# A change to a kernel

A Trainium2 kernel in raw Bass. Each change is traced through the code before it is run; then its result is given, and at the end why.

## The inputs

The reference program's inputs, by name, type and shape:

~~~text
L0_attn_hidden_states: float32 [4, 512, 128]
L0_attn_Wq: float32 [128, 128]
L0_attn_bq: float32 [128]
L0_attn_Wk: float32 [128, 128]
L0_attn_bk: float32 [128]
L0_attn_Wv: float32 [128, 128]
L0_attn_bv: float32 [128]
L0_attn_Wo: float32 [128, 128]
L0_attn_bo: float32 [128]
L0_ffn_Ws1: float32 [128, 512]
L0_ffn_bs1: float32 [512]
L0_ffn_Ws2: float32 [256, 128]
L0_ffn_bs2: float32 [128]
L0_ffn_We1: float32 [12, 128, 768]
L0_ffn_be1: float32 [12, 768]
L0_ffn_We2: float32 [12, 384, 128]
L0_ffn_be2: float32 [12, 128]
L0_ffn_Wr: float32 [128, 12]
L0_ffn_br: float32 [12]
L1_attn_W_in: float32 [128, 684]
L1_attn_W_out: float32 [256, 128]
L1_attn_dt_bias: float32 [4]
L1_attn_D_param: float32 [4]
L1_attn_Bn_g: float32 [64]
L1_attn_Bn_b: float32 [64]
L1_attn_Cn_g: float32 [64]
L1_attn_Cn_b: float32 [64]
L1_ffn_router_w: float32 [128, 8]
L1_ffn_w1: float32 [8, 128, 512]
L1_ffn_b1: float32 [8, 512]
L1_ffn_w2: float32 [8, 512, 128]
L1_ffn_b2: float32 [8, 128]
L1_ffn_gamma: float32 [8, 128]
L1_ffn_beta: float32 [8, 128]
~~~

## The kernel

This version passes the check below. Parts that the changes do not touch are left out, as marked.

~~~python
import concourse.bass as bass
from concourse import mybir
from contextlib import ExitStack
import math
FP32 = mybir.dt.float32
BF16 = mybir.dt.bfloat16
I32 = mybir.dt.int32
ALU = mybir.AluOpType
ACT = mybir.ActivationFunctionType
AX = mybir.AxisListType.X
P = 128
D = 128
BATCH, SEQ = 4, 512
TOK = BATCH * SEQ
TILES = TOK // P
TPB = SEQ // P
HEADS, HD = 16, 8
HALF = 64
# ... lines 19 to 21 left out
QK_ROWS = HD * len(Q_PARTS)
MAX_PARTS = 3
ROUND_MAGIC = 12582912.0
class Semaphores:
    def __init__(self, nc):
        self.nc, self.all = nc, []
    def new(self, name):
        self.all.append(self.nc.alloc_semaphore(name=name))
        return self.all[-1]
# ... lines 31 to 33 left out
class Signal:
    def __init__(self, ctx, nc, name):
        self.sem = ctx.new(name)
# ... lines 37 to 41 left out
class Chain:
    def __init__(self, ctx, nc, eng, name):
        self.eng, self.sem, self.n = eng, ctx.new(name), 0
# ... lines 45 to 57 left out
def stage_begin(nc, m, ctx, A):
    done = Signal(ctx, nc, "constants_done")
    filled = Signal(ctx, nc, "constants_filled")
    sem = ctx.new("loads")
# ... lines 62 to 64 left out
    with nc.Block() as block:
# ... lines 66 to 95 left out
        def _(dve):
            ones(nc.vector.memset(m["krep"][:, :, :, :], 1.0))
            split_biases(nc.vector, dve, m, 0, Chain(ctx, nc, dve, "bias0_chain"), *bias)
            ones(nc.vector.memset(m["Vext"][:, :, :, :], 1.0))
            dve.wait_ge(ones.sem, 2)
        @block.sync
        def _(sp):
            n = 0
            load_biases(sp, m, A["L0_ffn_be1"], A["L0_ffn_be2"], bias[0])
            def load(dst, src):
                nonlocal n
                sp.dma_start(dst, src).then_inc(sem, 16)
                n += 1
            load(m["X"][:, :, :], A["L0_attn_hidden_states"].rearrange("b (c p) d -> p (b c) d", p=P))
            for i, w in enumerate(("Wq", "Wk", "Wv", "Wo")):
                load(m["Wraw"][:, i * D:(i + 1) * D], A["L0_attn_" + w])
            load(m["bqk"][:, 0:1], A["L0_attn_bq"].rearrange("(p o) -> p o", o=1))
            load(m["bqk"][:, 1:2], A["L0_attn_bk"].rearrange("(p o) -> p o", o=1))
            def row(dst, src):
                load(dst, src.rearrange("(o n) -> o n", o=1).to_broadcast([P, src.shape[0]]))
            row(m["bv"][:, :], A["L0_attn_bv"])
            row(m["bo"][:, :], A["L0_attn_bo"])
            place_biases(sp, m, 0, *bias)
            load_shared0(sp, A, m, m["shared0"])
            sp.wait_ge(sem, 16 * n)
def load_shared0(eng, A, m, sem):
    def load(dst, src):
        eng.dma_start(dst, src).then_inc(sem, 16)
    def row(dst, src):
        load(dst, src.rearrange("(o n) -> o n", o=1).to_broadcast([P, src.shape[0]]))
# ... lines 126 to 133 left out
def bias_signals(nc, ctx, l):
    return ctx.new(f"bias{l}_loaded"), Signal(ctx, nc, f"bias{l}_split"), ctx.new(f"bias{l}_moved"), Signal(ctx, nc, f"bias{l}_zeroed")
def split_biases(v, dve, m, l, link, loaded, split, moved, zeroed):
    zeroed(v.memset(m["bias3"][l][:, :], 0.0))
    dve.wait_ge(loaded, 32)
# ... lines 139 to 143 left out
def load_biases(sp, m, b_up, b_down, loaded):
    sp.dma_start(m["b1rows"][:, :], b_up.rearrange("e (c p) -> (e c) p", p=P)).then_inc(loaded, 16)
    sp.dma_start(m["be"][:, :], b_down).then_inc(loaded, 16)
def place_biases(sp, m, l, loaded, split, moved, zeroed):
    sp.wait_ge(zeroed.sem, 1)
    for k in range(3):
        sp.wait_ge(split.sem, k + 1)
        sp.dma_start(m["bias3"][l][k:k + 1, :].rearrange("o (e w) -> o e w", e=m["be"].shape[0]),
                     m["be_parts"][:, k, :]).then_inc(moved, 16)
    sp.wait_ge(moved, 16 * 3)
def stage_project(nc, m, ctx):
    def sg(name):
        return Signal(ctx, nc, "proj_" + name)
    wT_ps, wT_sb, xT_ps, xT_sb = sg("wT_ps"), sg("wT_sb"), sg("xT_ps"), sg("xT_sb")
# ... lines 158 to 163 stand in the diff
        @block.tensor
        def _(pe):
            for i in range(4):
                last = nc.tensor.transpose(bank(7)[:, i * D:(i + 1) * D], m["Wraw"][:, i * D:(i + 1) * D], m["ident"][:, :])
            wT_ps(last)
            for b in range(BATCH):
                if b >= 2:
                    pe.wait_ge(xT_sb.sem, b - 1)
                for c in range(TPB):
                    last = nc.tensor.transpose(bank(b % 2)[:, c * P:(c + 1) * P], m["X"][:, b * TPB + c, :], m["ident"][:, :])
# ... lines 174 to 177 left out
                xT = m["XT"][:, b * SEQ:(b + 1) * SEQ]
                if b >= 1:
                    pe.wait_ge(q_read.sem, b)
                q_ps(nc.tensor.matmul(bank(2), lhsT=m["WT"][:, 0:D], rhs=xT, start=True, stop=True))
                if b >= 1:
                    pe.wait_ge(k_read.sem, b)
                k_ps(nc.tensor.matmul(bank(3), lhsT=m["WT"][:, D:2 * D], rhs=xT, start=True, stop=True))
                if b >= 1:
                    pe.wait_ge(v_sb.sem, 3 * b)
                for w in range(5):
                    lo, hi = max(0, P * w - HALF), min(SEQ, P * w + HALF)
                    out = (bank(4)[0:HALF, 384:512] if w == 0 else bank(5)[0:HALF, 0:P] if w == 4
                           else bank(4)[:, (w - 1) * P:w * P])
                    last = nc.tensor.matmul(out, lhsT=xT[:, lo:hi], rhs=m["WT"][:, 2 * D:3 * D], start=True, stop=True)
                v_ps(last)
        @block.scalar
        def _(act):
            act.wait_ge(wT_ps.sem, 1)
            wT_sb(nc.scalar.copy(m["WT"][:, :], bank(7)))
            for b in range(BATCH):
                act.wait_ge(xT_ps.sem, b + 1)
                xT_sb(nc.scalar.copy(m["XT"][:, b * SEQ:(b + 1) * SEQ], bank(b % 2)))
        @block.vector
        def _(dve):
            v = nc.vector
            link = Chain(ctx, nc, dve, "proj_chain")
            for b in range(BATCH):
                tok = slice(b * SEQ, (b + 1) * SEQ)
                for i, (ps, read, bk, parts) in enumerate(((q_ps, q_read, 2, m["q3"]), (k_ps, k_read, 3, m["k3"]))):
                    dve.wait_ge(ps.sem, b + 1)
                    if b >= 2:
                        dve.wait_ge(spilled[b - 2], 32)
# ... lines 210 to 219 left out
                def take(dst, src, n):
                    for i in range(n):
                        last = v.tensor_tensor(dst(i), src(i), bv[0:dst(i).shape[0]], ALU.add)
                    v_sb(last)
                def hd(ap):
                    return ap.rearrange("p (h d) -> p h d", h=HEADS)
# ... lines 226 to 231 stand in the diff
                for i, parts in enumerate((m["q3"], m["k3"])):
                    sp.wait_ge(qk_split.sem, 2 * b + i + 1)
                    sp.dma_start(m["qk_dram"][i, b].rearrange("k p t -> p k t"), parts[:, b % 2, :, :]).then_inc(spilled[b], 16)
                if b == 0:
                    sp.wait_ge(spilled[0], 32)
                    replicate(sp, m, 0, m["replicated"][0])
            for b in range(1, BATCH):
                sp.wait_ge(spilled[b], 32)
            sp.wait_ge(m["replicated"][0], REP_INC)
REP_DMAS = 2 * len(Q_PARTS) * 2
REP_INC = 16 * REP_DMAS
def replicate(sp, m, b, sem):
    for i, (dst, which) in enumerate(((m["qrep"], Q_PARTS), (m["krep"], K_PARTS))):
        for odd in range(2):
            for r, part in enumerate(which):
                src = m["qk_dram"][i, b, part].rearrange("(g o d) t -> o d g t", o=2, d=HD)[odd]
                p0 = HALF * odd + HD * r
                sp.dma_start(dst[p0:p0 + HD, b % 3, :, :], src).then_inc(sem, 16)
def stage_attention(nc, m, ctx, A):
    def sg(name):
        return Signal(ctx, nc, "att_" + name)
    s_ps, s_max, m_split, mT_ps, mT_sb = sg("s_ps"), sg("s_max"), sg("m_split"), sg("mT_ps"), sg("mT_sb")
    t_ps, exped, masked, o_ps, oT_sb = sg("t_ps"), sg("exped"), sg("masked"), sg("o_ps"), sg("oT_sb")
    oq_ps, ctx_sb, cT_ps, cT_sb, w_ps = sg("oq_ps"), sg("ctx_sb"), sg("cT_ps"), sg("cT_sb"), sg("w_ps")
# ... lines 256 to 261 stand in the diff
    MAXES = TPB * QUADS
    PROBS = WINDOWS * QUADS
    units = [("max", 0, i) for i in range(MAXES)]
# ... lines 265 to 269 left out
    number = {u: i for i, u in enumerate(units)}
# ... lines 271 to 283 left out
    with nc.Block() as block:
        @block.tensor
        def _(pe):
            def free(unit):
                i = number[unit]
                if i >= 3:
                    kind, b, k = units[i - 3]
                    if kind == "max":
# ... lines 292 to 294 left out
            def maxima(b, i):
# ... lines 296 to 305 left out
                for g in range(2):
                    for o in range(2):
                        rows = slice(HALF * o, HALF * o + QK_ROWS)
                        last = nc.tensor.matmul(out[:, o, g], lhsT=m["qrep"][rows, b % 3, 2 * q + g, j * P:(j + 1) * P],
                                                rhs=m["krep"][rows, b % 3, 2 * q + g, k0 + c0:k0 + c1],
# ... lines 311 to 321 left out
            def scores_t(b, i):
# ... lines 323 to 326 left out
                if quad == 0 and w <= TPB - 1:
                    pe.wait_ge(placed[b][w], 16 * 2 * MAX_PARTS)
                free(("prob", b, i))
                out = pair_of_banks(("prob", b, i))
                for g in range(2):
                    for o in range(2):
                        rows = slice(HALF * o, HALF * o + QK_ROWS + MAX_PARTS)
# ... lines 334 to 354 left out
            def by_query(n):
# ... lines 356 to 359 left out
                shared = max_t_before(b, j)
                if shared:
                    pe.wait_ge(mT_sb.sem, shared)
# ... lines 363 to 371 left out
                cT_ps(nc.tensor.transpose(bank(7)[:, 0:P], m["ctx"][:, n % 2, :], m["ident"][:, :]))
# ... lines 373 to 439 left out
                ctx_sb(v.tensor_tensor(m["ctx"][:, n % 2, :].rearrange("p (h d) -> p h d", h=HEADS), o[:, :, 0:HD],
                                       bcast_last(m["rden"][:, :], HD), ALU.mult))
# ... lines 442 to 471 left out
        def _(act):
# ... lines 473 to 483 left out
            def max_rows(n):
                act.wait_ge(mT_ps.sem, n + 1)
                b, j = divmod(n, TPB)
                if b >= 2:
                    act.wait_ge(placed[b - 2][j], 16 * 2 * MAX_PARTS)
# ... lines 489 to 519 left out
        def _(pool):
            for b in range(BATCH):
                for w in range(WINDOWS):
                    keys = HALF if w in (0, 4) else P
                    n = b * WINDOWS + w
                    for quad in range(QUADS):
                        pool.wait_ge(exped.sem, n * QUADS + quad + 1)
                        t = m["PT"][0:keys, n % 3, 4 * quad:4 * quad + 4, :]
                        if w >= 1:
                            last = nc.gpsimd.affine_select(out=t[:, :, 0:P], in_=t[:, :, 0:P], compare_op=ALU.is_ge, fill=0.0,
                                                           base=0, pattern=[[0, 4], [1, P]], channel_multiplier=-1)
                        if w <= 3:
                            last = nc.gpsimd.affine_select(out=t[:, :, P:2 * P], in_=t[:, :, P:2 * P], compare_op=ALU.is_ge,
                                                           fill=0.0, base=HALF if w == 0 else 0,
                                                           pattern=[[0, 4], [-1, P]], channel_multiplier=1)
                        masked(last)
        @block.sync
        def _(sp):
            def place(b, j):
                sp.wait_ge(mT_sb.sem, b * TPB + j + 1)
                for o in range(2):
                    for part in range(MAX_PARTS):
                        p = HALF * o + QK_ROWS + part
                        row = HEADS * part + o
                        sp.dma_start(m["qrep"][p:p + 1, b % 3, :, j * P:(j + 1) * P],
                                     m["m3"][row:row + HEADS - 1:2, b % 2, j * P:(j + 1) * P]).then_inc(placed[b][j], 16)
# ... lines 546 to 552 left out
                    sp.dma_start(m["W1x"][:, e, 0:768], A["L0_ffn_We1"][e]).then_inc(weights, 16)
            sp.wait_ge(t_ps.sem, PROBS)
            replicate(sp, m, 3, m["replicated"][3])
# ... lines 556 to 565 stand in the diff
    stored = ctx.new(name + "_stored")
    with nc.Block() as block:
        @block.vector
        def _(dve):
            v = nc.vector
            for n in range(TILES):
                cent(v.bn_stats(m["bn"][:, n, :], m["R"][:, n, :]))
            for n in range(TILES):
                dve.wait_ge(cent.sem, n + 1)
                last = cent(v.bn_aggr(m["mv"][:, n, :], m["bn"][:, n, :]))
            dve.wait_ge(cent.sem, 2 * TILES)
            stats(v.tensor_scalar(m["std"][:, :], m["mv"][:, :, 1], 1e-5, None, ALU.add))
            dve.wait_ge(rooted.sem, 1)
            stats(v.reciprocal(m["rstd"][:, :], m["root"][:, :]))
            dve.wait_ge(stats.sem, 2)
            for n in range(TILES):
                done(v.tensor_scalar(m["X"][:, n, :], m["R"][:, n, :], m["mv"][:, n, 0:1], m["rstd"][:, n:n + 1], ALU.subtract, ALU.mult))
        @block.scalar
        def _(act):
            act.wait_ge(stats.sem, 1)
            rooted(nc.scalar.activation(m["root"][:, :], m["std"][:, :], ACT.Sqrt))
        @block.sync
        def _(sp):
            if out_dram is not None:
                o = out_dram.rearrange("b (c p) d -> p (b c) d", p=P)
                for q in range(4):
                    sp.wait_ge(done.sem, 4 * (q + 1))
                    sp.dma_start(o[:, 4 * q:4 * q + 4, :], m["X"][:, 4 * q:4 * q + 4, :]).then_inc(stored, 16)
                sp.wait_ge(stored, 64)
            else:
                sp.wait_ge(done.sem, TILES)
def transpose_x(nc, pe, m, x_ps, x_sb, banks):
    for q in range(TILES // 4):
        if q >= 2:
            pe.wait_ge(x_sb.sem, q - 1)
        for c in range(4):
            last = nc.tensor.transpose(m["bank"](banks[q % 2])[:, c * P:(c + 1) * P], m["X"][:, 4 * q + c, :], m["ident"][:, :])
        x_ps(last)
def copy_xt(nc, act, m, x_ps, x_sb, banks):
    for q in range(TILES // 4):
        act.wait_ge(x_ps.sem, q + 1)
        x_sb(nc.scalar.copy(m["XT"][:, q * 512:(q + 1) * 512], m["bank"](banks[q % 2])))
def stage_router(nc, m, ctx, layer, E, tau, NT, Wr, br, shared):
    def sg(name):
        return Signal(ctx, nc, f"route{layer}_" + name)
# ... lines 611 to 617 stand in the diff
    bank = m["bank"]
    def shared_up(dve, v, q):
        for c in range(2):
            dve.wait_ge(h_act.sem, 2 * q + c + 1)
            dve.wait_ge(h_ps.sem, 4 * q + 3 + c)
            if q >= 1:
                dve.wait_ge(y_ps.sem, q)
            h_sb(v.scalar_tensor_tensor(m["sh_act"][:, c, :], bank(4 + c), m["bs1"][:, c:c + 1], m["sh_gate"][:, c, :],
                                        ALU.add, ALU.mult))
# ... lines 627 to 630 left out
    with nc.Block() as block:
        @block.tensor
        def _(pe):
            transpose_x(nc, pe, m, x_ps, x_sb, (0, 1))
            if layer == 1:
                pe.wait_ge(m["load1"], m["load1_n"])
            for n in range(TILES):
                pe.wait_ge(x_sb.sem, n // 4 + 1)
                last = nc.tensor.matmul(bank(2)[:, n * E:(n + 1) * E], lhsT=m["XT"][:, n * P:(n + 1) * P], rhs=Wr[:, :],
                                        start=True, stop=True)
            l_ps(last)
            def inverse():
                pe.wait_ge(slots.sem, 1)
                for i in range(KN):
                    last = nc.tensor.matmul(bank(3)[:, 0:3 * NT], lhsT=m["lo_hot"][:, i, :],
                                            rhs=m["hi_hot"][:, i, :, 0:NT], start=i == 0, stop=i == KN - 1)
                i_ps(last)
            if not shared:
# ... lines 649 to 651 left out
                for k in range(2):
                    for n in range(TILES):
# ... lines 654 to 656 left out
                        last = nc.tensor.transpose(bank(4 + g % 4)[0:E, n % 4 * P:(n % 4 + 1) * P],
                                                   m["rt"][3 + k][:, n * E:(n + 1) * E], m["ident"][:, :])
                        if n % 4 == 3:
                            oh_T(last)
                inverse()
            else:
                for q in range(4):
                    for c in (2, 3, 0, 1):
# ... lines 665 to 669 left out
                        h_ps(nc.tensor.matmul(bank(4 + c), lhsT=m["Ws1"][:, c * P:(c + 1) * P],
                                              rhs=m["XT"][:, q * 512:(q + 1) * 512], start=True, stop=True))
                    if q == 0:
                        pe.wait_ge(picked.sem, 1)
                        nc.tensor.matmul(bank(2)[:, 0:TILES * E], lhsT=m["tri_strict"][:, :], rhs=m["rt"][1][:, 0:TILES * E],
# ... lines 675 to 680 stand in the diff
                        if n >= 4:
                            pe.wait_ge(y_sb.sem, n // 4)
                        for k in range(2):
                            last = nc.tensor.matmul(bank(q % 2)[:, c * P:(c + 1) * P],
# ... lines 685 to 692 stand in the diff
            if layer == 1:
                for g in range(8):
                    act.wait_ge(oh_T.sem, g + 1)
                    ohT_sb(nc.scalar.copy(m["ohT"][:, g * 512:(g + 1) * 512], bank(4 + g % 4)[0:E, :]))
            if shared:
                for q in range(4):
                    for c in (2, 3):
                        act.wait_ge(h_ps.sem, 4 * q + c - 1)
                        if q >= 1:
                            act.wait_ge(h_sb.sem, 2 * (q - 1) + c - 1)
                        h_act(nc.scalar.activation(m["sh_gate"][:, c - 2, :], bank(4 + c), ACT.Gelu, bias=m["bs1"][:, c:c + 1]))
            act.wait_ge(gap.sem, 1)
            gexp(nc.scalar.activation(m["gexp"][:, :], m["gap"][:, :], ACT.Exp, scale=1.0 / tau))
        @block.vector
        def _(dve):
            v = nc.vector
            link = Chain(ctx, nc, dve, f"route{layer}_chain")
# ... lines 710 to 715 left out
            for k, oh in enumerate((OH1, OH2)):
# ... lines 717 to 720 left out
                link(v.tensor_reduce(m["first"][:, :], VAL, AX, ALU.min))
                link(v.tensor_tensor(oh, VAL, bcast_last(m["first"][:, :], E), ALU.is_equal))
                if k == 0:
# ... lines 724 to 731 stand in the diff
            link(v.memset(OFF[:, 0, :], 0.0))
            for n in range(1, TILES):
                link(v.tensor_tensor(OFF[:, n, :], OFF[:, n - 1, :], tot[:, n - 1, :], ALU.add))
# ... lines 735 to 741 left out
            link(v.tensor_scalar(m["base"][:, 0:E], m["start"][:, 0:E], float(P), None, ALU.mult))
            link(v.tensor_tensor(OFF, OFF, bcast_mid(m["base"][:, 0:E], TILES), ALU.add))
            link(v.tensor_tensor(OFF, OFF, cum, ALU.add))
            for k, oh in enumerate((OH1, OH2)):
# ... lines 746 to 761 stand in the diff
            link(v.tensor_scalar(m["eidf"][0:1, 0:NT], m["eidf"][0:1, 0:NT], 1.0, None, ALU.subtract))
            link(v.tensor_copy(m["eid"][0:1, 0:NT], m["eidf"][0:1, 0:NT]))
            dve.wait_ge(i_ps.sem, 1)
            used, number, row = (bank(3)[:, i * NT:(i + 1) * NT] for i in range(3))
# ... lines 766 to 774 stand in the diff
            link(v.tensor_copy(m["dest"][:, 0:NT], dst))
            if shared:
                for q in range(4):
                    if q >= 1:
                        shared_up(dve, v, q)
                    dve.wait_ge(y_ps.sem, q + 1)
                    dst = m["R"][:, 4 * q:4 * q + 4, :]
                    y_sb(v.tensor_tensor(dst, bank(q % 2).rearrange("p (t d) -> p t d", t=4), bcast_mid(m["bs2"][:, :], 4), ALU.add))
                    dve.wait_ge(y_sb.sem, q + 1)
                    link(v.tensor_tensor(dst, dst, m["X"][:, 4 * q:4 * q + 4, :], ALU.add))
            dve.wait_ge(gexp.sem, 1)
            link(v.tensor_scalar(m["w"][:, 0, :], m["gexp"][:, :], 1.0, None, ALU.add))
            link(v.reciprocal(m["w"][:, 0, :], m["w"][:, 0, :]))
# ... lines 788 to 798 stand in the diff
    def sg(name):
        return Signal(ctx, nc, f"exp{layer}_" + name)
# ... lines 801 to 807 stand in the diff
    KC = HID // P
    UPC = 2 * KC if glu else KC
    UP = UPC * P
    WIDE = UP + UPC
    act_done = act_sb if glu else gelu
# ... lines 813 to 816 left out
    def x_bank(t):
        return bank(5 * (t % SIDE))[:, 0:P]
    def y_bank(t):
        return bank(1 + 5 * (t % SIDE))[:, 0:D]
    def a_bank(t):
        return bank(2 + t % DEPTH)
    def g_bank(t):
        return bank(5 + t % DEPTH)
# ... lines 825 to 849 stand in the diff
                return pe.value_load(m["eid"][0:1, t:t + 1], min_val=0, max_val=E - 1)
            def x_t(t):
# ... lines 852 to 858 stand in the diff
                def chunks(out, first):
                    for c in range(KC):
                        k = first + c
                        last = nc.tensor.matmul(out[:, c * P:(c + 1) * P], lhsT=m["W1s"][:, t % DEPTH, k * P:(k + 1) * P],
                                                rhs=m["xTt"][:, t % DEPTH, :], start=True, stop=True)
                    return last
                if glu:
                    if t >= DEPTH:
                        pe.wait_ge(gelu.sem, KC * (t - DEPTH + 1))
                    g_ps(chunks(g_bank(t), KC))
                if t >= DEPTH:
                    pe.wait_ge(act_done.sem, per_tile * (t - DEPTH + 1))
                h_ps(chunks(a_bank(t), 0))
            def down(t, e):
# ... lines 873 to 876 left out
                nc.tensor.matmul(out, lhsT=m["ones3"][:, :], rhs=m["bias3"][layer][:, bass.ds(e * D, D)], start=True, stop=False)
                for k in range(KC):
                    last = nc.tensor.matmul(out, lhsT=m["act_sb"][:, t % DEPTH, k * P:(k + 1) * P],
                                            rhs=w2[:, bass.ds(e * (KC * D) + k * D, D)], start=False, stop=k == KC - 1)
                y_ps(last)
            bT_ps(nc.tensor.transpose(bank(3)[:, 0:E * UPC], m["b1rows"][:, :], m["ident"][0:E * UPC, 0:E * UPC]))
            x_t(0)
            x_t(1)
            for t in range(NT):
                if t + 2 < NT:
# ... lines 887 to 890 left out
            for t in (NT - 2, NT - 1):
                down(t, load_expert(t))
        @block.scalar
        def _(act):
            def x_copy(t):
                act.wait_ge(x_ps.sem, t + 1)
                if t >= DEPTH:
                    act.wait_ge(h_ps.sem, t - DEPTH + 1)
                x_sb(nc.scalar.copy(m["xTt"][:, t % DEPTH, :], x_bank(t)))
            def activate(t):
                act.wait_ge((g_ps if glu else h_ps).sem, t + 1)
                act.wait_ge(w_sb.sem, t + 1)
                if t >= DEPTH:
                    if glu:
                        act.wait_ge(act_sb.sem, t - DEPTH + 1)
                    else:
                        act.wait_ge(y_ps.sem, t - DEPTH + 1)
                src, dst, first = (g_bank(t), m["gate"], KC) if glu else (a_bank(t), m["act_sb"], 0)
                for c in range(KC):
                    k = UP + first + c
                    gelu(nc.scalar.activation(dst[:, t % DEPTH, c * P:(c + 1) * P], src[:, c * P:(c + 1) * P], ACT.Gelu,
                                              bias=m["W1s"][:, t % DEPTH, k:k + 1]))
            def y_copy(t):
                act.wait_ge(y_ps.sem, t + 1)
                if t >= SLOTS:
                    act.wait_ge(stored[t % SLOTS], 16 * (t // SLOTS))
# ... lines 917 to 930 left out
        def _(dve):
            v = nc.vector
            def weights(t):
                e = dve.value_load(m["eid"][0:1, t:t + 1], min_val=0, max_val=E - 1)
                if t >= DEPTH:
                    dve.wait_ge(h_ps.sem, t - DEPTH + 1)
                    dve.wait_ge(gelu.sem, KC * (t - DEPTH + 1))
                    if glu:
                        dve.wait_ge(act_sb.sem, t - DEPTH + 1)
                w_sb(v.tensor_copy(m["W1s"][:, t % DEPTH, :], wide[:, bass.ds(e * WIDE, WIDE)]))
            def x_copy(t):
                dve.wait_ge(x_ps.sem, t + 1)
                if t >= DEPTH:
                    dve.wait_ge(h_ps.sem, t - DEPTH + 1)
                x_sb(v.tensor_copy(m["xTt"][:, t % DEPTH, :], x_bank(t)))
            def y_copy(t):
                dve.wait_ge(y_ps.sem, t + 1)
                if t >= SLOTS:
                    dve.wait_ge(stored[t % SLOTS], 16 * (t // SLOTS))
                y_sb(v.tensor_copy(m["y_sb"][:, t % SLOTS, :], y_bank(t)))
            def multiply(t):
# ... lines 952 to 954 left out
                if t >= DEPTH:
                    dve.wait_ge(y_ps.sem, t - DEPTH + 1)
                for c in range(KC):
                    ins = v.scalar_tensor_tensor(m["act_sb"][:, t % DEPTH, c * P:(c + 1) * P], a_bank(t)[:, c * P:(c + 1) * P],
                                                 m["W1s"][:, t % DEPTH, UP + c:UP + c + 1], m["gate"][:, t % DEPTH, c * P:(c + 1) * P],
                                                 ALU.add, ALU.mult)
# ... lines 961 to 980 left out
def stage_combine(nc, m, ctx, layer):
    loaded = [ctx.new(f"comb{layer}_loaded{i}") for i in range(8)]
# ... lines 983 to 986 left out
    with nc.Block() as block:
        @block.sync
        def _(sp):
            for k in range(2):
                rows = m["y_dram"][layer][k * TOK:(k + 1) * TOK, :].rearrange("(c p) d -> p c d", p=P)
                for q in range(4):
                    tiles = slice(q * QUART, (q + 1) * QUART)
                    sp.dma_start(m["G"][k][:, tiles, :], rows[:, tiles, :]).then_inc(loaded[4 * k + q], 16)
        @block.vector
        def _(dve):
            v = nc.vector
            link = Chain(ctx, nc, dve, f"comb{layer}_chain")
            def arrived(k, n):
                if n % QUART == 0:
                    dve.wait_ge(loaded[4 * k + n // QUART], 16)
# ... lines 1002 to 1042 left out
            def _(act):
                act.wait_ge(stats.sem, 1)
                rooted(nc.scalar.activation(m["rstd2"][:, :], m["rstd2"][:, :], ACT.Sqrt))
            @block.tensor
            def _(pe):
                for i in range(2 * TILES):
                    if i >= 8:
                        pe.wait_ge(gb_used.sem, i - 7)
                    gb_ps(nc.tensor.matmul(bank(i % 8)[:, 0:2 * D], lhsT=m["ohT"][:, i * P:(i + 1) * P], rhs=m["gb"][:, :],
                                           start=True, stop=True))
INNER = 256
NH, HP = 4, 64
NS = 64
# ... lines 1056 to 1059 left out
def stage_ssm_front(nc, m, ctx, A):
    def sg(name):
        return Signal(ctx, nc, "sf_" + name)
    x_ps, x_sb, a_ps, b_ps, a_sb, b_sb, centred = (sg(x) for x in ("x_ps", "x_sb", "a_ps", "b_ps", "a_sb", "b_sb", "centred"))
# ... lines 1064 to 1073 left out
    with nc.Block() as block:
        @block.sync
        def _(sp):
# ... lines 1077 to 1079 left out
            def row(dst, src):
                sp.dma_start(dst, src.rearrange("(o n) -> o n", o=1).to_broadcast([P, src.shape[0]])).then_inc(rest, 16)
# ... lines 1082 to 1087 left out
            for dst, src in ((m["Wr1"][:, :], A["L1_ffn_router_w"]),
# ... lines 1089 to 1091 left out
                sp.dma_start(dst, src).then_inc(m["load1"], 16)
# ... lines 1093 to 1104 left out
                b_ps(nc.tensor.matmul(bank(4 + n % 2)[:, 0:PROJ - B0], lhsT=m["XT"][:, n * P:(n + 1) * P], rhs=m["Win"][:, B0:PROJ],
                                      start=True, stop=True))
# ... lines 1107 to 1117 left out
                a_ps(nc.tensor.matmul(bank(6 + n % 2)[:, 0:INNER], lhsT=m["XT"][:, n * P:(n + 1) * P], rhs=m["Win"][:, X0:B0],
                                      start=True, stop=True))
# ... lines 1120 to 1187 left out
        def _(dve):
# ... lines 1189 to 1208 left out
            link(v.tensor_tensor(m["sp"][:, :, :], PJs[:, :, DT0 - B0:TR0 - B0], bcast_mid(m["dtb"][:, :], TILES), ALU.add))
# ... lines 1210 to 1217 left out
            link(v.scalar_tensor_tensor(m["sp"][:, :, :], m["sp"][:, :, :], 0.0, m["sq"][:, :, :], ALU.max, ALU.add))
# ... lines 1219 to 1265 left out
            dst = m["BCt"][:, :, :, :].rearrange("p t k (n two) -> p t k n two", two=2)
# ... lines 1267 to 1278 left out
        def _(pool):
            g = nc.gpsimd
            for t, value in (("next", 0.0), ("corner", 0.0), ("tri_low", 1.0), ("sel", 0.0), ("half_pi", math.pi / 2)):
                filled(g.memset(m[t][:, :], value))
            pool.wait_ge(filled.sem, fill_count)
            def select(t, pattern, base, fill, op):
                made(g.affine_select(out=t, in_=t, compare_op=op, fill=fill, base=base, pattern=pattern, channel_multiplier=1))
            select(m["next"][:, :], [[-1, P]], -1, 1.0, ALU.not_equal)
            select(m["corner"][:, :], [[-1, P]], P - 1, 1.0, ALU.not_equal)
            select(m["tri_low"][:, :], [[-1, P]], -1, 0.0, ALU.is_ge)
            for w in range(2):
                for k in range(3):
                    if k or w:
                        pool.wait_ge(made.sem, made.n)
                    select(m["sel"][:, w * TILES:(w + 1) * TILES], [[-1, TILES]], -(3 * w + k) * TILES, 1.0, ALU.not_equal)
            pool.wait_ge(made.sem, made_count)
fill_count, made_count = 5, 9
def stage_ssm_scan(nc, m, ctx):
    def sg(name):
        return Signal(ctx, nc, "ss_" + name)
# ... lines 1299 to 1308 left out
    with nc.Block() as block:
# ... lines 1310 to 1383 left out
        def _(dve):
# ... lines 1385 to 1397 left out
            def state(i):
# ... lines 1399 to 1401 left out
                src, dst = bank(6)[0:NS, 0:INNER], m["S"][:, b, c % 2, :]
# ... lines 1403 to 1438 left out
        def _(pool):
            g = nc.gpsimd
            def scaled(i, name, coef, signal):
                n = order[i]
                signal(g.tensor_tensor(h4(m[name][:, i % 2, :]), h4(m["PJx"][:, n, :]), bcast_last(m[coef][:, n, :], HP), ALU.mult))
            for i in range(TILES):
                n = order[i]
                if i >= 2 and i < STATES:
                    pool.wait_ge(st_ps.sem, i - 1)
                if i < STATES:
                    scaled(i, "xae", "gD", xae)
                if i >= 2:
                    pool.wait_ge(y_ps.sem, i - 1)
                scaled(i, "xs", "skip", xs)
                scaled(i, "xab", "gam", xab)
        @block.scalar
        def _(act):
            for i in range(TILES):
                n = order[i]
                act.wait_ge(t_ps.sem, i + 1)
                if i >= 2:
                    act.wait_ge(g_ps.sem, i - 1)
                if i >= BATCH + 2:
                    act.wait_ge(cts.sem, i - BATCH - 1)
                t_sb(nc.scalar.copy(m["BT"][:, i % 2, :, :], bank(0)[0:NS, 0:2 * P].rearrange("p (k t) -> p k t", k=2)))
                act.wait_ge(l_ps.sem, i + 1)
                if i >= 2:
                    act.wait_ge(wgt.sem, i - 1)
                for h in range(NH):
                    decay(nc.scalar.activation(m["Ex"][:, i % 2, h, :], bank(2 + i % 2)[:, h * P:(h + 1) * P], ACT.Exp,
                                               bias=m["nE"][:, n, h:h + 1]))
def build(nc, A, out, stop=99):
    NT0, NT1 = 43, 39
    m = {}
    top = ExitStack()
    with top:
        made = {}
        def alloc(scope, **shapes):
            for name, (shape, dt) in shapes.items():
                made[name] = made.get(name, 0) + 1
                m[name] = scope.enter_context(nc.sbuf_tensor(f"{name}_{made[name]}", shape, dt))
# ... lines 1480 to 1482 left out
        alloc(top, ident=([P, P], FP32), identb=([P, P], BF16), tri=([P, P], FP32), tri_strict=([P, P], FP32),
              ones=([P, P], FP32), ones3=([P, P], BF16), band=([P, 2, 256], BF16), causal=([P, 4, P], BF16),
              iota_e=([P, TILES, 12], FP32), iota_j=([P, P], FP32), iota_p=([P, 1], FP32), iota_slot=([P, NT0], FP32),
              X=([P, TILES, D], FP32), R=([P, TILES, D], FP32),
              bn=([P, TILES, 6], FP32), mv=([P, TILES, 2], FP32), std=([P, TILES], FP32), root=([P, TILES], FP32),
              rstd=([P, TILES], FP32), flag=([1, 4], BF16),
              top=([P, 2, TILES], FP32), first=([P, TILES], FP32), gap=([P, TILES], FP32), gexp=([P, TILES], FP32),
# ... lines 1490 to 1496 stand in the diff
        m["bias3"] = [None, None]
        m["We2_dram"] = A["L0_ffn_We2"]
        layer0 = ExitStack()
        with layer0:
            alloc(layer0, br=([P, 12], FP32), bs2=([P, D], FP32), Wr0=([P, 12], FP32), Ws1=([P, 512], FP32),
                  Ws2=([P, 2, D], FP32), bs1=([P, 4], FP32), W1x=([P, 12, 774], FP32), b1rows=([72, P], FP32))
# ... lines 1503 to 1509 stand in the diff
                    alloc(proj, be=([12, D], FP32), be_parts=([12, 3, D], BF16))
                    stage_begin(nc, m, sems, A)
                    stage_project(nc, m, sems)
                alloc(att, PT=([P, 3, HEADS, 256], FP32), mx=([P, 2, HEADS], FP32), mparts=([P, 2, MAX_PARTS, HEADS], BF16),
                      m3=([MAX_PARTS * HEADS, 2, SEQ], BF16), mrest=([P, HEADS], FP32), rden=([P, HEADS], FP32), ctx=([P, 2, D], FP32), ctxT=([P, D], FP32), oT=([P, 512], FP32))
                stage_attention(nc, m, sems, A)
            alloc(layer0, We2=([P, 36, D], FP32))
            stage_layernorm(nc, m, sems, "ln0", out if stop == 0 else None)
# ... lines 1518 to 1528 stand in the diff
                tiles(moe, 0)
                alloc(moe, sh_gate=([P, 2, 512], FP32), sh_act=([P, 2, 512], FP32))
                stage_router(nc, m, sems, 0, 12, 1.5, NT0, m["Wr0"], m["br"], True)
                stage_experts(nc, m, sems, 0, NT0, 384, m["We2"], 12)
# ... lines 1533 to 1538 left out
        with ExitStack() as layer1:
            alloc(layer1, Wr1=([P, 8], FP32), W1x=([P, 8, 516], FP32), b1rows=([32, P], FP32), w2=([P, 32, D], FP32), gb=([8, 2 * D], FP32))
            m["bias3"][1] = layer1.enter_context(nc.sbuf_tensor("bias3_1", [P, 8 * D], BF16))
            with ExitStack() as ssm:
                alloc(ssm, Win=([P, PROJ], FP32), Wout=([P, 2, D], FP32), dtb=([P, 2 * NH], FP32), Dp=([P, NH], FP32),
                      lng=([P, 2, NS], FP32), lnb=([P, 2, NS], FP32), PJx=([P, TILES, INNER], FP32),
                      sz=([P, 2, TOK], FP32), sel=([P, 2 * TILES], BF16), FT=([6 * TILES, NH, P], BF16),
                      gam=([P, TILES, NH], FP32), gD=([P, TILES, NH], FP32), skip=([P, TILES, NH], FP32), nE=([P, TILES, NH], FP32),
                      eT=([P, TILES, NH], FP32), BCt=([P, TILES, 2, NS], FP32))
                with ExitStack() as front:
                    alloc(front, XT=([P, TOK], FP32), be=([8, D], FP32), be_parts=([8, 3, D], BF16),
# ... lines 1550 to 1556 left out
                with ExitStack() as scan:
                    alloc(scan, Ex=([P, 2, NH, P], FP32), W=([P, 2, NH, P], FP32), BT=([NS, 2, 2, P], FP32), CTs=([NS, 2, NH, P], FP32),
                          S=([NS, BATCH, 2, INNER], FP32), xab=([P, 2, INNER], FP32), xae=([P, 2, INNER], FP32), xs=([P, 2, INNER], FP32),
# ... lines 1560 to 1564 left out
            with ExitStack() as moe:
                tiles(moe, 1)
                alloc(moe, ohT=([8, 2 * TOK], FP32), bn2=([P, 2 * TILES, 6], FP32), mv2=([P, 2 * TILES, 2], FP32),
                      rstd2=([P, 2 * TILES], FP32))
                stage_router(nc, m, sems, 1, 8, 1.0, NT1, m["Wr1"], None, False)
                stage_experts(nc, m, sems, 1, NT1, 512, m["w2"], 8)
# ... lines 1571 to 1587 left out
~~~

## The check

Each version is built for the chip and then run in the instruction-level simulator with its race detector on. The run must end, and the outputs must be finite and agree with the reference within bounds. A version can fail by a data race, a semaphore race, a deadlock, NaN or inf, wrong values, a read of memory that it has not written, or a refusal by the build. The simulator fills memory that was never written with NaN and refuses most reads of bytes that still belong to an earlier tile.

## Change 1, to the kernel above

~~~diff
--- before.py
+++ after.py
@@ -158,6 +158,7 @@
     q_ps, k_ps, v_ps = sg("q_ps"), sg("k_ps"), sg("v_ps")
     q_read, k_read, qk_split, v_sb = sg("q_read"), sg("k_read"), sg("qk_split"), sg("v_sb")
     spilled = [ctx.new(f"proj_spilled{b}") for b in range(BATCH)]
+    zero = sg("zero")
     m["replicated"] = [ctx.new(f"qk_replicated{b}") for b in range(BATCH)]
     bank = m["bank"]
     with nc.Block() as block:
@@ -226,6 +227,10 @@
                 take(lambda i: m["Vext"][:, 5 * b + 1 + i, :, 0:HD], lambda i: hd(bank(4)[:, i * P:(i + 1) * P]), 3)
                 take(lambda i: m["Vext"][0:HALF, 5 * b, :, 0:HD], lambda i: hd(bank(4)[0:HALF, 384:512]), 1)
                 take(lambda i: m["Vext"][0:HALF, 5 * b + 4, :, 0:HD], lambda i: hd(bank(5)[0:HALF, 0:P]), 1)
+        @block.gpsimd
+        def _(pool):
+            zero(nc.gpsimd.memset(m["zrow"][:, :], 0.0))
+            pool.wait_ge(zero.sem, 1)
         @block.sync
         def _(sp):
             for b in range(BATCH):
@@ -256,6 +261,7 @@
     r_sb, clear, xb_sb = sg("r_sb"), sg("clear"), sg("xb_sb")
     placed = [[ctx.new(f"att_max_placed{b}_{j}") for j in range(TPB)] for b in range(BATCH)]
     weights = ctx.new("layer0_weights_loaded")
+    cleared = ctx.new("sorted_rows_cleared")
     bank = m["bank"]
     QUADS = HEADS // 4
     WINDOWS = TPB + 1
@@ -556,10 +562,15 @@
             for b in range(2, BATCH):
                 for j in range(TPB):
                     place(b, j)
+            for rows in m["xs_dram"]:
+                run = rows.shape[0] * D // P // 8
+                sp.dma_start(rows.rearrange("(p r) d -> p (r d)", p=P).rearrange("p (k x) -> p k x", k=8),
+                             m["zrow"][:, 0:run].unsqueeze(1).to_broadcast([P, 8, run])).then_inc(cleared, 16)
             for b in range(BATCH):
                 for j in range(TPB):
                     sp.wait_ge(placed[b][j], 16 * 2 * MAX_PARTS)
             sp.wait_ge(weights, 16 * 12)
+            sp.wait_ge(cleared, 16 * 2)
             sp.wait_ge(m["shared0"], 16 * SHARED0_DMAS)
 def stage_layernorm(nc, m, ctx, name, out_dram=None):
     stats, rooted, done, cent = (Signal(ctx, nc, name + s) for s in ("_stats", "_rooted", "_done", "_agg"))
@@ -611,7 +622,8 @@
     x_ps, x_sb, l_ps, picked, c_ps = sg("x_ps"), sg("x_sb"), sg("l_ps"), sg("picked"), sg("c_ps")
     gap, gexp, slots, zz = sg("gap"), sg("gexp"), sg("slots"), sg("zz")
     h_ps, h_act, h_sb, y_ps, y_sb = sg("h_ps"), sg("h_act"), sg("h_sb"), sg("y_ps"), sg("y_sb")
-    spilled = ctx.new(f"route{layer}_spilled")
+    placed, sent = sg("placed"), [ctx.new(f"route{layer}_sent{k}") for k in range(2)]
+    m["xs_loaded"] = [ctx.new(f"sorted{layer}_loaded{i}") for i in range(SLOTS)]
     down_loaded = ctx.new(f"route{layer}_down_loaded")
     KN = 2 * TILES
     oh_T, ohT_sb, i_ps = sg("oh_T"), sg("ohT_sb"), sg("i_ps")
@@ -675,6 +687,7 @@
                                          start=True, stop=True)
                         c_ps(nc.tensor.matmul(bank(3)[:, 0:TILES * E], lhsT=m["ones"][:, :], rhs=m["rt"][1][:, 0:TILES * E],
                                               start=True, stop=True))
+                        inverse()
                     pe.wait_ge(h_sb.sem, 2 * (q + 1))
                     for c in range(4):
                         n = 4 * q + c
@@ -685,8 +698,6 @@
                                                     lhsT=m["sh_act"][:, k, c * P:(c + 1) * P], rhs=m["Ws2"][:, k, :],
                                                     start=k == 0, stop=k == 1)
                     y_ps(last)
-                    if q == 0:
-                        inverse()
         @block.scalar
         def _(act):
             copy_xt(nc, act, m, x_ps, x_sb, (0, 1))
@@ -724,8 +735,6 @@
                     link(v.scalar_tensor_tensor(L, OH1, -3.0e38, L, ALU.mult, ALU.add))
             picked(v.tensor_tensor(EQ, OH1, OH2, ALU.add))
             gap(v.tensor_tensor(m["gap"][:, :], m["top"][:, 1, :], m["top"][:, 0, :], ALU.subtract))
-            if shared:
-                shared_up(dve, v, 0)
             dve.wait_ge(c_ps.sem, 1)
             cum = bank(2)[:, 0:TILES * E].rearrange("p (t e) -> p t e", e=E)
             tot = bank(3)[:, 0:TILES * E].rearrange("p (t e) -> p t e", e=E)
@@ -746,16 +755,20 @@
                 link(v.tensor_tensor(VAL, OFF, oh, ALU.mult))
                 link(v.tensor_reduce(m["posf"][:, k, :], VAL, AX, ALU.add))
             posf = m["posf"][:, :, :].rearrange("p k n -> p (k n)")
+            placed(v.tensor_copy(m["posi"][:, :], posf))
             hi = m["hi"][:, :]
             link(v.tensor_scalar(hi, posf, (P - 1) / -2.0, 1.0 / P, ALU.add, ALU.mult))
             link(v.tensor_scalar(hi, hi, ROUND_MAGIC, None, ALU.add))
             link(v.tensor_scalar(hi, hi, ROUND_MAGIC, None, ALU.subtract))
+            dve.wait_ge(placed.sem, 1)
             link(v.scalar_tensor_tensor(posf, hi, -float(P), posf, ALU.mult, ALU.add))
             link.loose(v.tensor_tensor(m["lo_hot"][:, :, :], bcast_mid(m["iota_j"][:, 0:P], KN), bcast_last(posf, P), ALU.is_equal))
             hot = m["hi_hot"][:, :, :, 0:NT]
             link(v.tensor_tensor(hot[:, :, 0, :], bcast_mid(m["iota_j"][:, 0:NT], KN), bcast_last(hi, NT), ALU.is_equal))
             link.loose(v.tensor_tensor(hot[:, :, 1, :], hot[:, :, 0, :], bcast_last(m["iota_j"][:, 0:KN], NT), ALU.mult))
             slots(v.tensor_scalar(hot[:, :, 2, :], hot[:, :, 0, :], m["iota_p"][:, 0:1], None, ALU.mult))
+            if shared:
+                shared_up(dve, v, 0)
             cmp = m["cmp"][0:1, 0:NT * E].rearrange("p (j e) -> p j e", e=E)
             link(v.tensor_tensor(cmp, bcast_mid(m["start"][0:1, 0:E], NT), bcast_last(m["iota_j"][0:1, 0:NT], E), ALU.is_le))
             link(v.tensor_reduce(m["eidf"][0:1, 0:NT], cmp, AX, ALU.add))
@@ -766,9 +779,6 @@
             dst, pad = m["dst"][:, 0:NT], m["pad"][:, 0:NT]
             link(v.tensor_copy(dst, row))
             link(v.scalar_tensor_tensor(dst, number, float(P), dst, ALU.mult, ALU.add))
-            link(v.tensor_scalar(pad, dst, float(TOK), -float(TOK), ALU.is_ge, ALU.mult))
-            link(v.tensor_tensor(pad, pad, dst, ALU.add))
-            link(v.tensor_copy(m["token"][:, 0:NT], pad))
             link(v.tensor_scalar(pad, used, -1.0, 1.0, ALU.mult, ALU.add))
             link(v.tensor_tensor(pad, pad, m["iota_slot"][:, 0:NT], ALU.mult))
             link(v.tensor_tensor(dst, dst, pad, ALU.add))
@@ -788,11 +798,26 @@
             link(v.tensor_tensor(m["w"][:, 1, :], m["w"][:, 0, :], m["gexp"][:, :], ALU.mult))
         @block.sync
         def _(sp):
-            sp.dma_start(m["x_dram"][layer].rearrange("(c p) d -> p c d", p=P), m["X"][:, :, :]).then_inc(spilled, 16)
             if shared:
                 sp.dma_start(m["We2"][:, :, :], m["We2_dram"].rearrange("e (c p) d -> p (e c) d", p=P)).then_inc(down_loaded, 16)
                 sp.wait_ge(down_loaded, 16)
-            sp.wait_ge(spilled, 16)
+            for k in range(2):
+                sp.wait_ge(sent[k], 16 * TILES)
+            for t in range(SLOTS):
+                load_sorted(sp, m, layer, t)
+        @block.gpsimd
+        def _(pool):
+            pool.wait_ge(placed.sem, 1)
+            for k in range(2):
+                for n in range(TILES):
+                    i = k * TILES + n
+                    nc.gpsimd.indirect_dma_start(
+                        out=m["xs_dram"][layer][:, :], out_offset=bass.IndirectOffsetOnAxis(ap=m["posi"][:, i:i + 1], axis=0),
+                        in_=m["X"][:, n, :], in_offset=None).then_inc(sent[k], 16)
+            for k in range(2):
+                pool.wait_ge(sent[k], 16 * TILES)
+def load_sorted(sp, m, layer, t):
+    sp.dma_start(m["xin"][:, t, :], m["xs_dram"][layer][t * P:(t + 1) * P, :]).then_inc(m["xs_loaded"][t % SLOTS], 16)
 SLOTS = 8
 DEPTH = 3
 def stage_experts(nc, m, ctx, layer, NT, HID, W2, E):
@@ -801,7 +826,7 @@
     bT_ps, bias_sb, w_sb = sg("bT_ps"), sg("bias_sb"), sg("w_sb")
     x_ps, x_sb, g_ps, h_ps, gelu, act_sb = sg("x_ps"), sg("x_sb"), sg("g_ps"), sg("h_ps"), sg("gelu"), sg("act_sb")
     y_ps, y_sb = sg("y_ps"), sg("y_sb")
-    loaded = [ctx.new(f"exp{layer}_loaded{i}") for i in range(SLOTS)]
+    loaded = m["xs_loaded"]
     stored = [ctx.new(f"exp{layer}_stored{i}") for i in range(SLOTS)]
     bank = m["bank"]
     glu = layer == 0
@@ -825,25 +850,22 @@
     with nc.Block() as block:
         @block.gpsimd
         def _(pool):
-            def gather(t):
-                if t >= SLOTS:
-                    pool.wait_ge(x_ps.sem, t - SLOTS + 1)
-                nc.gpsimd.indirect_dma_start(
-                    out=m["xin"][:, t % SLOTS, :], out_offset=None, in_=m["x_dram"][layer][:, :],
-                    in_offset=bass.IndirectOffsetOnAxis(ap=m["token"][:, t:t + 1], axis=0)).then_inc(loaded[t % SLOTS], 16)
             def scatter(t):
                 pool.wait_ge(y_sb.sem, t + 1)
                 nc.gpsimd.indirect_dma_start(
                     out=m["y_dram"][layer][:, :], out_offset=bass.IndirectOffsetOnAxis(ap=m["dest"][:, t:t + 1], axis=0),
                     in_=m["y_sb"][:, t % SLOTS, :], in_offset=None).then_inc(stored[t % SLOTS], 16)
-            for t in range(SLOTS):
-                gather(t)
             for t in range(NT):
                 scatter(t)
-                if t + SLOTS < NT:
-                    gather(t + SLOTS)
             for i in range(SLOTS):
                 pool.wait_ge(stored[i], 16 * len(range(i, NT, SLOTS)))
+        @block.sync
+        def _(sp):
+            for t in range(SLOTS, NT):
+                sp.wait_ge(loaded[t % SLOTS], 16 * (t // SLOTS))
+                load_sorted(sp, m, layer, t)
+            for i in range(SLOTS):
+                sp.wait_ge(loaded[i], 16 * len(range(i, NT, SLOTS)))
         @block.tensor
         def _(pe):
             def load_expert(t):
@@ -852,7 +874,7 @@
                 pe.wait_ge(loaded[t % SLOTS], 16 * (t // SLOTS + 1))
                 if t >= SIDE:
                     pe.wait_ge(x_sb.sem, t - SIDE + 1)
-                x_ps(nc.tensor.transpose(x_bank(t), m["xin"][:, t % SLOTS, :], m["ident"][:, :]))
+                x_ps(nc.tensor.transpose(x_bank(t), m["xin"][:, t, :], m["ident"][:, :]))
             def up(t):
                 pe.wait_ge(w_sb.sem, t + 1)
                 pe.wait_ge(x_sb.sem, t + 1)
@@ -1490,7 +1512,7 @@
               cnt=([P, 12], FP32), start=([P, 12], FP32), base=([P, 12], FP32), posf=([P, 2, TILES], FP32),
               w=([P, 2, TILES], FP32),
               eidf=([1, NT0], FP32), eid=([1, NT0], I32))
-        m["x_dram"] = [nc.dram_tensor(f"token_rows{l}", [TOK, D], FP32, kind="Internal").ap() for l in range(2)]
+        m["xs_dram"] = [nc.dram_tensor(f"sorted_rows{l}", [nt * P, D], FP32, kind="Internal").ap() for l, nt in enumerate((NT0, NT1))]
         m["y_dram"] = [nc.dram_tensor(f"expert_rows{l}", [2 * TOK + nt * P, D], FP32, kind="Internal").ap()
                        for l, nt in enumerate((NT0, NT1))]
         m["qk_dram"] = nc.dram_tensor("qk_parts", [2, BATCH, 3, P, SEQ], BF16, kind="Internal").ap()
@@ -1503,7 +1525,7 @@
             m["bias3"][0] = layer0.enter_context(nc.sbuf_tensor("bias3_0", [P, 12 * D], BF16))
             with ExitStack() as att:
                 alloc(att, WT=([P, 4 * D], FP32), bv=([P, D], FP32), bo=([P, D], FP32), Vext=([P, 20, HEADS, HD + 1], FP32),
-                      qrep=([P, 3, 8, SEQ], BF16), krep=([P, 3, 8, SEQ], BF16))
+                      qrep=([P, 3, 8, SEQ], BF16), krep=([P, 3, 8, SEQ], BF16), zrow=([P, 688], FP32))
                 with ExitStack() as proj:
                     alloc(proj, Wraw=([P, 4 * D], FP32), bqk=([P, 2], FP32), q3=([P, 2, 3, SEQ], BF16), k3=([P, 2, 3, SEQ], BF16),
                           rest=([P, SEQ], FP32), XT=([P, TOK], FP32))
@@ -1518,11 +1540,11 @@
             if stop == 0:
                 return
             def tiles(scope, l):
-                alloc(scope, XT=([P, TOK], FP32), xin=([P, SLOTS, D], FP32), xTt=([P, DEPTH, P], FP32), gate=([P, DEPTH, 384], FP32), act_sb=([P, DEPTH, 512], FP32),
+                alloc(scope, XT=([P, TOK], FP32), xin=([P, NT0, D], FP32), xTt=([P, DEPTH, P], FP32), gate=([P, DEPTH, 384], FP32), act_sb=([P, DEPTH, 512], FP32),
                       W1s=([P, DEPTH, 774 if l == 0 else 516], FP32), y_sb=([P, SLOTS, D], FP32))
                 alloc(scope, cmp=([1, NT0 * 12], FP32), hi=([P, 2 * TILES], FP32), lo_hot=([P, 2 * TILES, P], BF16),
-                      hi_hot=([P, 2 * TILES, 3, NT0], BF16), dst=([P, NT0], FP32), pad=([P, NT0], FP32), token=([P, NT0], I32),
-                      dest=([P, NT0], I32))
+                      hi_hot=([P, 2 * TILES, 3, NT0], BF16), dst=([P, NT0], FP32), pad=([P, NT0], FP32),
+                      posi=([P, 2 * TILES], I32), dest=([P, NT0], I32))
                 m["rt"] = [scope.enter_context(nc.sbuf_tensor(f"route{l}_tmp{i}", [P, TILES * 12], FP32)) for i in range(6)]
                 m["G"] = [scope.enter_context(nc.sbuf_tensor(f"gathered{l}_{k}", [P, TILES, D], FP32)) for k in range(2)]
             with ExitStack() as moe:
~~~

### Trace

1. Hunks in order.
 - Project: new Signal `zero`; Pool memsets `m["zrow"]`.
 - Attention: new semaphore `cleared`; SP issues two DMAs from `zrow` into both `m["xs_dram"]` tensors and waits 32.
 - Router semaphores: `spilled` goes; `placed`, `sent[0..1]` and `m["xs_loaded"]` (8) arrive.
 - Router PE: `inverse()` moves before the `h_sb` wait of q=0.
 - Router DVE: `shared_up(dve, v, 0)` moves behind `slots`; `posi` is written; the `token` computation is removed.
 - Router SP: the `x_dram` spill goes; `sent` waits and eight `load_sorted` calls arrive. Router Pool: 32 indirect scatters.
 - Experts: `loaded` becomes the router's list; Pool gathers go; an SP loop loads tiles 8..NT-1; PE reads `xin[:, t, :]`.
 - Allocation: `xs_dram`, `zrow` [128, 688], `xin` with 43 tiles, `posi` in, `token` and `x_dram` out.

2. Zero source. Pool writes all 688 columns, then `pool.wait_ge(zero.sem, 1)`. The reader is in the later attention Block. `zrow` lives in `att`, which encloses both stages. For layer 0, `run` = 5504*128/128/8 = 688; for layer 1, 4992/8 = 624. Thus 8*688 = 43*128 and 8*624 = 39*128, so each destination row is covered exactly. The source repeats (step 0), which the Trainium skill permits for a DMA source; the destination names each element once. Closed.

3. Is the clear ordered before the scatter and before `zrow` dies? `sp.wait_ge(cleared, 16 * 2)` needs both full increments before the attention block ends. Two DMAs share the semaphore, but only the total is awaited, so partial counts cannot satisfy it. `m["xs_dram"]` is created ahead of the `layer0` scope, hence before `stage_attention`.

4. Router cycle on PE, layer 0. PE q=0 issues h_ps for c=2,3,0,1, waits `picked` 1, issues bank 2 and bank 3 (`c_ps`), and then `inverse()` waits `slots` 1. DVE reaches `slots` after `picked`, `gap`, `c_ps` 1 and `placed` 1, none of which needs `inverse` or `h_sb`. Afterwards DVE runs `shared_up(0)`: `h_act` 1 and `h_ps` 3, then `h_act` 2 and `h_ps` 4, the `h_ps` ones all issued by PE before `inverse`. ACT's q=0 gelus need only h_ps 1 and 2. PE then waits `h_sb` 2, which arrives. DVE next waits `i_ps` 1, already issued. Had `shared_up` stayed ahead it would also have closed; there is no cycle. For q=1 ACT needs `h_sb` 1 and 2, supplied by the moved call.

5. Does `inverse()` overwrite bank 3 while DVE still reads `tot`? The OFF loop reads `tot` through `link`, and `slots` depends on the chain that follows. The `Chain` body is left out, but unlinked consumers such as `slots` itself read the output of linked instructions, and the new ones use it in the same manner. DVE's later reads of bank 3 follow `i_ps`; no printed later PE write of this block targets bank 3 (shared products use 4 to 7, outputs use 0 and 1). Closed.

6. The moved `shared_up`. Its sources are banks 4 and 5, `sh_gate` and `bs1`; its destination is `sh_act`. Between its old and new places nothing touches these. PE's q=1 writes to banks 4 and 5 come after the `h_sb` 2 wait in PE order. Closed by `pe.wait_ge(h_sb.sem, 2 * (q + 1))`.

7. `posi`. `placed(v.tensor_copy(m["posi"][:, :], posf))` reads posf after the linked reduction for k=1. The next three linked instructions write only `hi`. posf is overwritten only after `dve.wait_ge(placed.sem, 1)`, so the copy has read and finished. Shapes are [128, 32] on both sides, fp32 to int32 in SBUF, with integers below 5504, exact in fp32. The value is captured before the remainder is taken, so it is the full position. Pool waits the same increment before using it as offsets.

8. Scatter meaning. Column i = k*16+n matches `p k n -> p (k n)`, and the source `m["X"][:, n, :]` holds tokens n*128+p. The old code inverted position = 128*hi+lo into a slot's token; now the token's row goes straight to that position. Are rows unique? The cumulative count uses `tri_strict` over OH1+OH2, plus per-tile and per-expert offsets, so token-expert pairs have distinct positions, and no index repeats inside or across DMAs. The first column is 0, a middle one 16 (k=1, n=0), the last 31. Concurrent scatters touch disjoint rows and need no order. X is only read in this router block by printed lines.

9. Unused slots. The old path gave them a token row; now rows never scattered hold zeros from step 3. Layer 1 uses its own cleared tensor, not layer 0's leftovers. Their outputs still go to padding rows by `dest`, whose computation keeps the `pad` lines using `used` and `iota_slot`. `pad` itself is first written by `pad = 1 - used`, so removing the earlier writes leaves no unwritten read. Zero inputs give finite expert values.

10. Load after scatter. SP waits `sent[k]` at 16*16 = 256 for both k. Each has exactly 16 DMAs of +16, so 256 means every one has landed, as the Trainium skill's DMA page requires for a DMA reading what another wrote. Only then is `load_sorted` 0..7 issued. These loads may cross into the experts Block; `xin` belongs to `moe`, which spans both, and PE waits before reading.

11. Semaphore counts across the boundary. Loads 0..7 bring each list entry to 16. Experts SP at t=8 waits `loaded[0]` 16, then issues; t=23 waits `loaded[7]` 32; t=42 waits `loaded[2]` 80. At most one load per semaphore is in flight, so PE's thresholds at t=0 (16), t=23 (48) and t=42 (96) each mean that load landed, which avoids the skill's warning on two DMAs sharing a semaphore. The final waits are 96 for i=0..2 and 80 otherwise; for NT=39, 80 for i=0..6 and 64 for i=7. All match.

12. Removal of the gather's `x_ps` wait. It guarded slot reuse, but `xin[:, t, :]` is now written once per t in 0..42, so there is no write-after-read hazard. The expert Pool keeps `y_sb` before each scatter and its `stored` sums; it no longer reads `token`.

13. Space. In layer 0's MoE scope xin grows from 4096 to 22016 bytes. Printed tensors there come to about 104 KB, layer0's to about 63 KB and the top ones to about 25 KB, near 192 KB against roughly 213 KB usable. Attention comes to a similar 192 KB with `zrow`'s 2752 bytes. The margin exceeds 5 KiB, although a few `alloc` lines are left out.

14. Semaphore budget. The net gain is `zero`, `cleared`, two `sent` and `placed`, less `spilled`: four more. The total cannot be formed, since `Semaphores`' remaining lines and several stages are left out. Other uses of `x_dram` or `token` in omitted lines are likewise unseen; no printed line keeps one.

15. Weighing. No fault follows from the printed lines. The riskiest new access is the SP read of `xs_dram` rows filled by 32 Pool scatters over the earlier clear; `sp.wait_ge(sent[k], 16 * TILES)` closes the scatter side and `sp.wait_ge(cleared, 16 * 2)` the clear side. The residue is the unseen semaphore total. The forecast is a pass.

Verdict before the run: it passes the check (chance of passing: 84 in 100).

### Result

The version passed the check. It also gave the right result on a Trainium2 chip.

## Why change 1 passed

A near version produced NaN or inf:

~~~text
NonfiniteError: sorted_rows0 has 6656 nan elements, 40.625%
~~~

From that version to this one:

~~~diff
--- before.py
+++ after.py
@@ -159,4 +159,5 @@
     q_read, k_read, qk_split, v_sb = sg("q_read"), sg("k_read"), sg("qk_split"), sg("v_sb")
     spilled = [ctx.new(f"proj_spilled{b}") for b in range(BATCH)]
+    zero = sg("zero")
     m["replicated"] = [ctx.new(f"qk_replicated{b}") for b in range(BATCH)]
     bank = m["bank"]
@@ -227,4 +228,8 @@
                 take(lambda i: m["Vext"][0:HALF, 5 * b, :, 0:HD], lambda i: hd(bank(4)[0:HALF, 384:512]), 1)
                 take(lambda i: m["Vext"][0:HALF, 5 * b + 4, :, 0:HD], lambda i: hd(bank(5)[0:HALF, 0:P]), 1)
+        @block.gpsimd
+        def _(pool):
+            zero(nc.gpsimd.memset(m["zrow"][:, :], 0.0))
+            pool.wait_ge(zero.sem, 1)
         @block.sync
         def _(sp):
@@ -257,4 +262,5 @@
     placed = [[ctx.new(f"att_max_placed{b}_{j}") for j in range(TPB)] for b in range(BATCH)]
     weights = ctx.new("layer0_weights_loaded")
+    cleared = ctx.new("sorted_rows_cleared")
     bank = m["bank"]
     QUADS = HEADS // 4
@@ -557,8 +563,13 @@
                 for j in range(TPB):
                     place(b, j)
+            for rows in m["xs_dram"]:
+                run = rows.shape[0] * D // P // 8
+                sp.dma_start(rows.rearrange("(p r) d -> p (r d)", p=P).rearrange("p (k x) -> p k x", k=8),
+                             m["zrow"][:, 0:run].unsqueeze(1).to_broadcast([P, 8, run])).then_inc(cleared, 16)
             for b in range(BATCH):
                 for j in range(TPB):
                     sp.wait_ge(placed[b][j], 16 * 2 * MAX_PARTS)
             sp.wait_ge(weights, 16 * 12)
+            sp.wait_ge(cleared, 16 * 2)
             sp.wait_ge(m["shared0"], 16 * SHARED0_DMAS)
 def stage_layernorm(nc, m, ctx, name, out_dram=None):
@@ -1515,5 +1526,5 @@
             with ExitStack() as att:
                 alloc(att, WT=([P, 4 * D], FP32), bv=([P, D], FP32), bo=([P, D], FP32), Vext=([P, 20, HEADS, HD + 1], FP32),
-                      qrep=([P, 3, 8, SEQ], BF16), krep=([P, 3, 8, SEQ], BF16))
+                      qrep=([P, 3, 8, SEQ], BF16), krep=([P, 3, 8, SEQ], BF16), zrow=([P, 688], FP32))
                 with ExitStack() as proj:
                     alloc(proj, Wraw=([P, 4 * D], FP32), bqk=([P, 2], FP32), q3=([P, 2, 3, SEQ], BF16), k3=([P, 2, 3, SEQ], BF16),
~~~

The place most easily broken is the padding in `xs_dram`. `stage_router` scatters 2 * 2048 = 4096 token rows. `sorted_rows0` has 43 * 128 = 5504 rows, so 1408 receive no scatter, yet `load_sorted` reads every 128-row tile in full. The old gather gave every slot some token row.

The clearing DMA sourced from `m["zrow"]` gives those rows zeros. `sp.wait_ge(cleared, 16 * 2)` makes both clears land before attention ends, hence before any scatter. `sp.wait_ge(sent[k], 16 * TILES)` then holds the loads until all 16 scatters of each `k` have landed.

The near version lacks `zero`, the memset, `cleared`, the two DMAs and `zrow`. Its message counts 6656 NaN elements, 40.625%. That makes 16384 = 128 * 128 elements, one tile, with 6656 / 128 = 52 unwritten rows. Likely the read is a `load_sorted` of a partly filled tile; the message does not name the instruction.

The deciding rule comes from the check: memory never written holds NaN. The wait for full increments before a dependent DMA is the Trainium skill's. This version also gave the right result on a chip; the near version on a chip is not run.

The trace in hindsight. The forecast was right. Steps 3 and 9 decided it: the clear lands before the scatters, and "rows never scattered hold zeros"; step 10 closed the load side.

Step 14's "four more" counts `stage_router` once. `stage_router` runs for two layers, each adding two `sent` and `placed` and dropping `spilled`, net 2. With `zero` and `cleared` the change makes 2 + 2 * 2 = 6 more allocations; the `loaded` lists only move.

Step 5 rested on the left-out `Chain` body and on how existing code uses it. Step 8's unique positions rested partly on left-out lines that compute `m["cnt"]` and `m["start"]`, which go into `OFF`. Steps 13 and 14 leaned on left-out allocations. The pass settles for this build the doubts about space, the semaphore total and hidden uses of `token` or `x_dram`.

To carry over. When a gather that fills every slot becomes a scatter into a padded DRAM buffer that is then loaded in whole tiles, count scattered rows against buffer rows. Find who writes the remainder and which wait lands that write before both the scatter and the load.
